# A change to a kernel

A Trainium2 kernel in raw Bass for eight cores. Each change is traced through the code before it is run; then its result is given, and at the end why.

## The inputs

From the reference program:

~~~python
kernel_name = 'mk_flamingo_gated_d1_seqx_r4_f24a72'
~~~

The reference program's inputs, by name, type and shape, before any split over the cores:

~~~text
x: float32 [32, 128, 512]
ctx_1024: float32 [32, 128, 256]
fside_BxSx2_0: float32 [32, 128, 2]
g_xattn: float32 [1]
g_ffn: float32 [1]
L0_xattn_Wq: float32 [512, 512]
L0_xattn_Wkv: float32 [256, 1024]
L0_xattn_Wout: float32 [512, 512]
L0_xattn_bout: float32 [512]
L0_ffn_w1: float32 [2048, 512]
L0_ffn_b1: float32 [2048]
L0_ffn_ln_g: float32 [2048]
L0_ffn_ln_b: float32 [2048]
L0_ffn_w2: float32 [512, 2048]
L0_ffn_b2: float32 [512]
~~~

## The kernel

This version passes the check below. Parts that the changes do not touch are left out, as marked.

~~~python
from contextlib import ExitStack
import numpy as np
import concourse.bass as bass
from concourse import mybir
F32 = mybir.dt.float32
F32R = mybir.dt.float32r
BF16 = mybir.dt.bfloat16
F16 = mybir.dt.float16
U32 = mybir.dt.uint32
ALU = mybir.AluOpType
ACT = mybir.ActivationFunctionType
AX_X = mybir.AxisListType.X
AX_XY = mybir.AxisListType.XY
P = 128
HEADS = 32
EPS = 1e-5
CLIP = 1e-5
QMAX = 127.0
ROUND = 1.5 * 2.0 ** 23
# ... lines 20 to 26 stand in the diff
HIGH_BITS = 0xFFFFF000
EXPONENT = 0x7F800000
def at_least(eng, sem, value):
    if value > 0:
        eng.wait_ge(sem, value)
class Steps:
    def __init__(self, eng, sem, base):
        self.eng, self.sem, self.count = eng, sem, base
    def then(self, ins):
        self.count += 1
        ins.then_inc(self.sem, 1)
        self.eng.wait_ge(self.sem, self.count)
def some(steps, n):
    for _ in range(n):
        if next(steps, 0) == 0:
            return
def build(nc, x, ctxT, pos, g_xattn, g_ffn, Wq, Wkv, Wout, bout, w1T_in, b1, ln_g, ln_b, w2T_in, b2, out):
    NT, S, D = x.shape
    KC = ctxT.shape[2]
    F = ln_g.shape[0]
    HD = D // HEADS
    assert S == P and HD == 16 and D == 512
    KD, KF = D // P, F // P
# ... lines 50 to 53 left out
    PAIRS = HEADS // 2
    NOC = 4
# ... lines 56 to 58 left out
    SOFTMAX_SCALE = float(1.0 / np.sqrt(np.float32(HD)))
    with ExitStack() as keep:
        def sb(name, shape, dt=F32):
            return keep.enter_context(nc.sbuf_tensor(name, shape, dt))
        def sem(name):
            return keep.enter_context(nc.semaphore(name))
        identf, identb, identh = sb("identf", [P, P]), sb("identb", [P, P], BF16), sb("identh", [P, P], F16)
        ones = sb("ones", [P, P])
        sel = sb("sel", [P, HEADS], BF16)
        neg_half, minus_round = sb("neg_half", [P, 1]), sb("minus_round", [P, 1])
        is_lo, not_lo = sb("is_lo", [P, 1]), sb("not_lo", [P, 1])
        w1T, w2T = sb("w1T", [P, KD, F], BF16), sb("w2T", [P, KF, D], BF16)
        Wq_sb, Wkv_sb, Wo_sb = sb("Wq_sb", [P, KD, D]), sb("Wkv_sb", [P, KC, 2 * D]), sb("Wo_sb", [P, KD, D])
        b1s = sb("b1s", [P, 512], F32R)
        bout_row, b2_row = sb("bout_row", [P, D]), sb("b2_row", [P, D])
        gates, tgate = sb("gates", [P, 2]), sb("tgate", [P, 2])
        wsum, sw, inv_sw = sb("wsum", [P, 2 * NW]), sb("sw", [P, 2]), sb("inv_sw", [P, 2])
        dq2_row = sb("dq2_row", [P, 1])
        posT = sb("posT", [P, NT, AXES])
# ... lines 78 to 86 stand in the diff
        neg_mu1, rs1 = sb("neg_mu1", [P, NT]), sb("rs1", [P, NT])
        xn_mem = sb("xn_mem", [P, 2, D])
        xn = [xn_mem[:, n, :] for n in range(2)]
        xT, aT, cT = sb("xT", [P, KD, P]), sb("aT", [P, KD, P]), sb("cT", [P, NT, KC, P])
        QT, KT = ([sb(f"{name}{n}", [P, PAIRS, P], F16) for n in range(2)] for name in ("QT", "KT"))
        v_sb = [sb(f"v_sb{n}", [P, HEADS, 2 * HD]) for n in range(2)]
        neg_max, nm, mT = sb("neg_max", [P, HEADS]), sb("nm", [P, 2, 2, HEADS], BF16), sb("mT", [P, P], BF16)
# ... lines 94 to 100 stand in the diff
        f2 = {n: sb(f"f2_{n}", [P, NT]) for n in ("sum", "neg_mu", "var", "rstd", "ms", "rms", "clip", "scale",
                                                  "mul", "dq")}
        amax2, ssq2 = sb("amax2", [P, NT, 2]), sb("ssq2", [P, NT, 2])
        x1n = sb("x1n", [P, D])
        b1f, b1h = sb("b1f", [P, D]), x1n
# ... lines 106 to 109 left out
        pv_mem = sb("pv_mem", [P, 4, D])
        zqT_mem = sb("zqT_mem", [P, NT * KC * P])
        stage = [sb(f"stage{n}", [P, CW]) for n in range(2 * NW - 1)]
        rope_c = [rope_mem[:, n, :] for n in range(2)]
        rope_s = [rope_mem[:, 2 + n, :] for n in range(2)]
        roped = rope_c
        halves = [halves_mem[:, 2 * n:2 * n + 2, :].rearrange("p c n -> p (c n)").bitcast(F16)
                  .rearrange("p (h s d) -> p h s d", h=HEADS, s=4) for n in range(2)]
        HI, LO = (slice(0, 3, 2), slice(0, 2)), (1, 2)
# ... lines 119 to 128 left out
        banks = keep.enter_context(nc.psum_tensor("bank", [P, 8, 512], F32))
        bank = [banks[:, n, :] for n in range(8)]
        bS, bO, bR = bank[0:2], bank[2:4], bank[4:8]
        shifted_octet, score_octet = banks[:, 0:2, :], banks[:, 5:7, :]
# ... lines 133 to 151 stand in the diff
        s_ln1, s_rs1, s_xn, s_xb = sem("s_ln1"), sem("s_rs1"), sem("s_xn"), sem("s_xb")
        s_xTp, s_xT = sem("s_xTp"), sem("s_xT")
        s_q, s_k, s_v = sem("s_q"), sem("s_k"), sem("s_v")
        s_rope, s_roped, s_qhi, s_qlo = sem("s_rope"), sem("s_roped"), sem("s_qhi"), sem("s_qlo")
        s_stk, s_stc, s_vs = sem("s_stk"), [sem("s_stc_act"), sem("s_stc_dve")], sem("s_vs")
        s_S, s_max, s_nm, s_mTp, s_mT = (sem(n) for n in ("s_S", "s_max", "s_nm", "s_mTp", "s_mT"))
        s_ST, s_exp, s_PV, s_oT, s_oq = (sem(n) for n in ("s_ST", "s_exp", "s_PV", "s_oT", "s_oq"))
        s_rden, s_norm, s_aTp, s_aT = (sem(n) for n in ("s_rden", "s_norm", "s_aTp", "s_aT"))
        s_o, s_x1 = sem("s_o"), sem("s_x1")
        s_ln2, s_rs2, s_x1n, s_amax1, s_q1, s_inv, s_hi3 = (sem(n) for n in ("s_ln2", "s_rs2", "s_x1n", "s_amax1",
                                                                            "s_q1", "s_inv", "s_hi3"))
        s_xq, s_xqTp, s_xqT, s_r3T, s_xb2 = (sem(n) for n in ("s_xq", "s_xqTp", "s_xqT", "s_r3T", "s_xb2"))
        s_h, s_silu, s_gelu, s_mu3, s_var3, s_rs3 = (sem(n) for n in ("s_h", "s_silu", "s_gelu", "s_mu3", "s_var3",
                                                                     "s_rs3"))
        s_z1, s_z, s_amax3, s_ssq, s_rms3, s_qz, s_dq2 = (sem(n) for n in ("s_z1", "s_z", "s_amax3", "s_ssq", "s_rms3",
                                                                          "s_qz", "s_dq2"))
        s_inv_sw = sem("s_inv_sw")
        s_zq, s_zqTp, s_zqT, s_y, s_out = ([sem("s_zq_pool"), sem("s_zq_dve")], sem("s_zqTp"), [sem("s_zqT_act"), sem("s_zqT_dve")],
                                           sem("s_y"), sem("s_out"))
        STK = 4
        BY_ACT = (0, 1, 3, 4, 5, 7)
# ... lines 173 to 178 stand in the diff
            m = (q - NW) * (KF // NW)
            return w2T[:, m:m + KF // NW, :].rearrange("p c n -> p (c n)")
        def integers(t, first, n):
            return t[:, first:first + n].bitcast(F16)[:, 0:2 * n:2]
        def lane(t, n):
            return t[:, n:n + 1]
        with nc.Block() as block:
# ... lines 186 to 194 stand in the diff
                    sp.dma_start(rows[:, t, :], x[t, :, :]).then_inc(s_x[t], 16)
                sp.dma_start(raw[0], w1T_in[:, 0, :]).then_inc(s_load[0], 16)
                sp.dma_start(gates[:, 0:1], g_xattn.partition_broadcast(P)).then_inc(s_gates, 16)
                sp.dma_start(gates[:, 1:2], g_ffn.partition_broadcast(P)).then_inc(s_gates, 16)
                for q in range(1, NW):
                    sp.dma_start(raw[q], w1T_in[:, q, :]).then_inc(s_load[q], 16)
                sp.dma_start(bout_row[:, :], bout.partition_broadcast(P)).then_inc(s_bout, 16)
                sp.dma_start(b2_row[:, :], b2.partition_broadcast(P)).then_inc(s_bout, 16)
                sp.wait_ge(s_b1z, 1)
# ... lines 204 to 206 left out
                sp.dma_start(Wo_sb[:, :, :], Wout).then_inc(s_mat[2], 16)
                for q in range(NW, 2 * NW):
                    sp.dma_start(raw[q], w2T_in[:, q - NW, :]).then_inc(s_load[q], 16)
# ... lines 210 to 217 left out
            def _(pe):
                def product(dst, lhsT, W, cols, signal):
                    chunks = len(lhsT)
                    for c in range(chunks):
                        ins = pe.matmul(dst, lhsT[c], W[:, c, cols], start=(c == 0), stop=(c == chunks - 1))
                        if c == chunks - 1:
                            ins.then_inc(signal, 1)
                        yield
                def rows_transposed(t):
                    pe.wait_ge(s_xn, t + 1)
                    at_least(pe, s_xT, t)
                    if t == 2:
                        pe.wait_ge(s_mT, 1)
                    if t == 3:
                        pe.wait_ge(s_scale, 1)
                    for j in range(KD):
                        ins = pe.transpose(bR[0][:, P * j:P * j + P], xn[t % 2][:, P * j:P * j + P], identf[:, :])
# ... lines 235 to 240 stand in the diff
                    if t == 3:
                        pe.wait_ge(s_rope, 5)
                    yield from product(q_bank[t][:, :], [xT[:, c, :] for c in range(KD)], Wq_sb, slice(0, D), s_q)
                def keys(t):
                    pe.wait_ge(s_mat[1], 16)
                    pe.wait_ge(s_ctx, 16)
                    if t > 1:
                        pe.wait_ge(s_max, NOC * t)
                    yield from product(k_bank[t][:, :], [cT[:, t, c, :] for c in range(KC)], Wkv_sb, slice(0, D), s_k)
                def values(t):
# ... lines 251 to 290 stand in the diff
                    pe.wait_ge(s_nm, 2 * t + 2)
                    pe.wait_ge(s_xT, min(t + 2, NT))
                    if t == 1:
# ... lines 294 to 296 left out
                    pe.transpose(bR[0][:, :].bitcast(BF16)[:, 0:P],
                                 nm[:, :, :, :].rearrange("p a b h -> p (a b h)"), identb[:, :]).then_inc(s_mTp, 1)
                def shifted(t, j):
# ... lines 300 to 306 stand in the diff
                            head = slice(64 * i, 64 * i + 64)
                            pe.matmul(bS[i][:, P * p:P * p + P], KT[t % 2][head, 4 * j + p, :],
                                      QT[t % 2][head, 4 * j + p, :], start=True, stop=False)
                        for i in range(2):
                            head, n = slice(64 * i, 64 * i + 64), 8 * j + 4 * i + p
                            ins = pe.matmul(bS[i][:, P * p:P * p + P], sel[head, n:n + 1].broadcast_to([64, P]),
                                            mT[head, :], start=False, stop=True)
                    ins.then_inc(s_ST, 1)
                def weighted_values(t, j):
                    pe.wait_ge(s_exp, t * NOC + j + 1)
                    if j == 0:
                        pe.wait_ge(s_vs, t + 1)
                        at_least(pe, s_norm, t)
                        if t == 0:
                            pe.wait_ge(s_rope, 3)
# ... lines 322 to 326 left out
                    for i in range(2):
                        k = 2 * j + i
                        for p in range(4):
                            ins = pe.matmul(bO[k // 4][32 * p:32 * p + 32, P * (k % 4):P * (k % 4) + P],
# ... lines 331 to 333 left out
                def tokens_back(t, half):
                    pe.wait_ge(s_oT, 2 * t + half + 1)
                    for j in range(4):
                        ins = pe.transpose(bO[half][:, P * j:P * j + P], oT[half][:, P * j:P * j + P], identf[:, :])
                    ins.then_inc(s_oq, 1)
                def attention_transposed(t):
                    pe.wait_ge(s_norm, t + 1)
                    for j in range(KD):
                        ins = pe.transpose(bO[1][:, P * j:P * j + P], attn[:, P * j:P * j + P], identf[:, :])
# ... lines 343 to 353 left out
                def quantised_row(t):
# ... lines 355 to 361 left out
                    src = integers(x1n, 0, D)
# ... lines 363 to 367 left out
                def hidden(t):
                    for n in range(NF):
# ... lines 370 to 386 left out
                        for kc in range(KD):
                            ins = pe.matmul(dst[:, :], xqT[:, t, kc, :], w1T[:, kc, 512 * n:512 * n + 512],
# ... lines 389 to 391 left out
                def hidden_rows(t, half):
# ... lines 393 to 395 left out
                    for j in range(8):
                        m = 8 * half + j
                        ins = pe.transpose(bO[half][:, :].bitcast(F16)[:, P * j:P * j + P],
                                           integers(z[t], P * m, P), identh[:, :])
                    ins.then_inc(s_zqTp, 1)
                def ffn_out(t, half):
# ... lines 402 to 406 left out
                    for m in range(8 * half, 8 * half + 8):
                        ins = pe.matmul(bS[t % 2][:, :], zqT[:, m, :], w2T[:, m, :], start=(m == 0),
                                        stop=(m == KF - 1))
                    if half == 1:
                        ins.then_inc(s_y, 1)
                def awake(times, where):
                    for _ in range(times):
                        pe.matmul(where[:, 0:P], identf[:, :], identf[:, :], start=True, stop=True)
# ... lines 415 to 440 stand in the diff
                    values_next = values(r)
                    outp = out_projection(b - 1) if b else iter(())
                    queries_next = queries(n)
# ... lines 444 to 476 left out
                    keys_next = keys(n)
# ... lines 478 to 543 left out
                for t in range(NT):
# ... lines 545 to 547 left out
                    else:
                        awake(6, bS[1])
                    hidden_rows(t, 0)
                    hidden_rows(t, 1)
                    if t > 1:
                        awake(3, bR[0])
                    ffn_out(t, 0)
# ... lines 555 to 562 stand in the diff
                    act.activation(abs_junk[BY_ACT.index(q) % 2], raw[q], ACT.Abs,
                                   accum_out=wsum[:, q:q + 1]).then_inc(s_wsum[1], 1)
                def ternary(q):
# ... lines 566 to 572 left out
                def rows_out(t):
                    act.wait_ge(s_xTp, t + 1)
                    at_least(act, s_q, t)
                    act.activation(xT[:, :, :].rearrange("p c n -> p (c n)"), bR[0][:, :],
# ... lines 577 to 583 stand in the diff
                                   .broadcast_to([P, HEADS, 2, HD]), ACT.Copy).then_inc(s_qhi, 1)
                def values(t):
                    act.wait_ge(s_v, t + 1)
                    act.wait_ge(s_one, 2)
                    at_least(act, s_PV, NOC * (t - 1))
                    act.activation(v_sb[t % 2][:, :, 0:HD], v_bank[t][:, :].rearrange("p (h d) -> p h d", d=HD),
                                   ACT.Copy).then_inc(s_vs, 1)
                def stack_out(t, n):
# ... lines 592 to 598 stand in the diff
                    act.activation(probs[j % 2], shifted_octet, ACT.Exp,
                                   scale=e_scale[:, t:t + 1]).then_inc(s_exp, 1)
                def values_out(t, half):
                    act.wait_ge(s_PV, t * NOC + 2 * half + 2)
                    at_least(act, s_oq, 2 * (t - 1) + half + 1)
                    act.activation(oT[half], bO[half][:, :], ACT.Copy).then_inc(s_oT, 1)
                def attention_out(t):
                    act.wait_ge(s_aTp, t + 1)
                    at_least(act, s_o, t)
                    act.activation(aT[:, :, :].rearrange("p c n -> p (c n)"), bO[1][:, :],
                                   ACT.Copy).then_inc(s_aT, 1)
# ... lines 610 to 615 left out
                def gelu(t):
                    act.wait_ge(s_silu, NF * (t + 1))
                    act.activation(hid[t], hid[t], ACT.Gelu,
                                   accum_out=lane(f2["sum"], t)).then_inc(s_gelu, 1)
# ... lines 620 to 627 left out
                def variance(t):
                    act.wait_ge(s_mu3, t + 1)
                    junk_free()
                    act.activation(junk, hid[t], ACT.Square, bias=lane(f2["neg_mu"], t),
                                   accum_out=lane(f2["var"], t)).then_inc(s_var3, 1)
                    junk_uses["variance"] += 1
                def squares(t):
                    for half in range(2):
# ... lines 636 to 638 left out
                        act.activation(junk[:, HF * half:HF * half + HF], z[t][:, HF * half:HF * half + HF],
                                       ACT.Square, accum_out=ssq2[:, t, half:half + 1]).then_inc(s_ssq, 1)
                    junk_uses["squares"] += 2
                def integers_out(t):
                    act.wait_ge(s_zqTp, 2 * t + 1)
                    at_least(act, s_y, t)
                    act.activation(zqT[:, 0:8, :].rearrange("p c n -> p (c n)"), bO[0][:, :].bitcast(F16), ACT.Copy,
                                   bias=-F16_BASE).then_inc(s_zqT[0], 1)
                def silu_row(t):
                    for n in range(NF):
# ... lines 649 to 666 stand in the diff
                chunk_sum(1)
                chunk_sum(3)
                for b in range(NT - 2):
# ... lines 670 to 749 left out
            def _(pool):
# ... lines 751 to 753 left out
                def rounded(q):
# ... lines 755 to 759 left out
                    pool.tensor_scalar(whole_numbers[q], raw[q], lane(sw, q // NW), ROUND, ALU.mult,
                                       ALU.add).then_inc(s_round, 1)
# ... lines 762 to 765 left out
                def plus_bout(t):
                    pool.wait_ge(s_xn, t + 1)
                    pool.wait_ge(s_gbias, 1)
                    pool.tensor_tensor(rows[:, t, :], rows[:, t, :], bout_row[:, :], ALU.add).then_inc(s_xb, 1)
                def rotated(t, n):
                    pool.wait_ge(s_rope, 2 * t + n + 1)
# ... lines 772 to 778 stand in the diff
                def ffn_norms(t):
                    step = Steps(pool, s_rs2, RS2_STEPS * t)
                    pool.wait_ge(s_ln2, 2 * t + 2)
                    var, rstd, ms = mv2[:, t, 1:2], lane(f1["rstd"], t), lane(f1["ms"], t)
                    step.then(pool.tensor_scalar(lane(f1["neg_mu"], t), mv2[:, t, 0:1], -1.0, 1.0, ALU.mult, ALU.mult))
# ... lines 784 to 816 left out
                for n in range(2):
                    pool.memset(v_sb[n][:, :, HD:2 * HD], 1.0).then_inc(s_one, 1)
                pool.wait_ge(s_consts, 5)
# ... lines 820 to 825 left out
                deviations(0, 1)
                normalised(0)
                for n in range(2):
# ... lines 829 to 838 stand in the diff
                rotated(1, 1)
                low_half(1, 0)
                low_half(1, 1)
# ... lines 842 to 885 left out
            def _(dve):
                def chunk_sum(q):
                    dve.wait_ge(s_load[q], 16)
                    dve.tensor_reduce(wsum[:, q:q + 1], raw[q], AX_X, ALU.add,
                                      apply_absolute_value=True).then_inc(s_wsum[0], 1)
                def scale(n):
                    dve.wait_ge(s_tot, n + 1)
                    dve.tensor_reduce(lane(inv_sw, n), bR[0][:, 0:NW], AX_X, ALU.add).then_inc(s_inv_sw, 1)
# ... lines 894 to 897 left out
                    dve.reciprocal(lane(sw, n), lane(inv_sw, n)).then_inc(s_scale, 1)
                def rotate(t, n):
                    src, cs, sn, ready = ((q_bank[t], cs_q, sn_q, s_q), (k_bank[t], cs_k, sn_k, s_k))[n]
# ... lines 901 to 907 stand in the diff
                    dve.tensor_tensor(view(rope_s[n]), view(src[:, :])[:, :, :, ::-1],
                                      sn[:, t, :, :].unsqueeze(1).broadcast_to([P, HEADS, NANG, 2]),
                                      ALU.mult).then_inc(s_rope, 1)
                def stack_out(t, n):
# ... lines 912 to 922 stand in the diff
                    dve.wait_ge(s_max, NOC * (t + 1))
                    dve.tensor_copy(nm[:, :, 0, :], twice).then_inc(s_nm, 1)
                    dve.wait_ge(s_nm, 2 * t + 1)
                    dve.tensor_tensor(nm[:, :, 1, :], twice, nm[:, :, 0, :], ALU.subtract).then_inc(s_nm, 1)
                def maxima_out(t):
                    dve.wait_ge(s_mTp, t + 1)
                    at_least(dve, s_ST, NOC * t)
                    dve.tensor_copy(mT[:, :], bR[0][:, :].bitcast(BF16)[:, 0:P]).then_inc(s_mT, 1)
                def normalise(t):
# ... lines 932 to 936 left out
                    for half in range(2):
                        dve.wait_ge(s_rden, 2 * t + half + 1)
                        for o in range(2):
                            src = bO[half][:, :].rearrange("p (j o q e) -> p j o q e", j=2, o=2, q=4)[:, :, o, :, 0:HD]
# ... lines 941 to 944 left out
                            ins = dve.tensor_tensor(dst, src, den.unsqueeze(3).broadcast_to([P, 2, 4, HD]), ALU.mult)
# ... lines 946 to 956 left out
                def row_factors(t):
# ... lines 958 to 977 left out
                    dve.tensor_tensor(parts[:, :, 1], inv_dq.broadcast_to([P, NF]), parts[:, :, 0],
                                      ALU.subtract).then_inc(s_inv, 1)
                def row_integers_out(t):
                    dve.wait_ge(s_xqTp, t + 1)
                    dve.tensor_scalar(xqT[:, t, :, :].rearrange("p c n -> p (c n)"),
                                      bQ[t][:, :].bitcast(F16)[:, 0:KD * P], F16_BASE, None,
                                      ALU.subtract).then_inc(s_xqT, 1)
                    dve.tensor_copy(r3T[:, t, :], bQ[t][:, 256:256 + P]).then_inc(s_r3T, 1)
                def centred(t):
# ... lines 987 to 993 stand in the diff
                        dve.wait_ge(s_PV, NOC * NT)
                    if t == 3:
                        dve.wait_ge(s_tern, 2 * NW)
                    zt = z[t]
                    dve.scalar_tensor_tensor(zt[:, :], hid[t], lane(f2["neg_mu"], t), g_row[:, :], ALU.add,
# ... lines 999 to 1009 left out
                def normed_maxima(t):
                    zt = z[t]
                    for half in range(2):
                        dve.wait_ge(s_z, 2 * t + half + 1)
                        dve.tensor_reduce(amax2[:, t, half:half + 1], zt[:, HF * half:HF * half + HF], AX_X, ALU.max,
                                          apply_absolute_value=True).then_inc(s_amax3, 1)
# ... lines 1016 to 1032 left out
                def result(t):
# ... lines 1034 to 1036 left out
                    dve.scalar_tensor_tensor(rows[:, t, :], bS[t % 2][:, :], lane(f2["dq"], t), rows[:, t, :],
                                             ALU.mult, ALU.add).then_inc(s_out, 1)
                dve.memset(ones[:, :], 1.0).then_inc(s_consts, 1)
                dve.memset(neg_half[:, :], -0.5).then_inc(s_consts, 1)
                dve.memset(minus_round[:, :], -ROUND).then_inc(s_consts, 1)
# ... lines 1042 to 1044 left out
                dve.tensor_copy(identb[:, :], identf[:, :]).then_inc(s_consts, 1)
                dve.tensor_copy(identh[:, :], identf[:, :]).then_inc(s_consts, 1)
                dve.wait_ge(s_consts, 5)
                def statistics(t):
                    dve.wait_ge(s_x[t], 16)
# ... lines 1050 to 1067 stand in the diff
                        trig.then(dve.tensor_scalar(turn[:, :, :], ang[:, :, :], turns, ROUND, ALU.mult, ALU.add))
                    else:
                        trig.then(dve.tensor_scalar(turn[:, :, :], ang[:, :, :], shift, turns, ALU.add, ALU.mult))
                        trig.then(dve.tensor_scalar(turn[:, :, :], turn[:, :, :], ROUND, None, ALU.add))
                    trig.then(dve.tensor_scalar(turn[:, :, :], turn[:, :, :], ROUND, None, ALU.subtract))
                    trig.then(dve.scalar_tensor_tensor(dst[:, :, :], turn[:, :, :], -TWO_PI_HI, ang[:, :, :],
                                                       ALU.mult, ALU.add))
                    trig.then(dve.scalar_tensor_tensor(dst[:, :, :], turn[:, :, :], -TWO_PI_LO, dst[:, :, :],
                                                       ALU.mult, ALU.add))
                    if shift != 0.0:
                        trig.then(dve.tensor_scalar(dst[:, :, :], dst[:, :, :], shift, None, ALU.add))
# ... lines 1079 to 1108 stand in the diff
                dve.tensor_tensor(sn_k[:, :, :, :].rearrange("p t f e -> p t (f e)"),
                                  sinT[:, :, :, :].rearrange("p t f e -> p t (f e)"),
                                  c_rec[:, :].unsqueeze(2).broadcast_to([P, NT, 2 * NANG]),
                                  ALU.mult).then_inc(s_cs, 1)
# ... lines 1113 to 1122 stand in the diff
                for j in range(NOC):
                    maximum(0, j)
                maxima_cut(0)
# ... lines 1126 to 1211 left out
def kernel(x, ctx_1024, fside_BxSx2_0, g_xattn, g_ffn, L0_xattn_Wq, L0_xattn_Wkv, L0_xattn_Wout, L0_xattn_bout,
# ... lines 1213 to 1215 left out
    B, S, D = x.shape
    NT = B // CORES
    DC, F = ctx_1024.shape[2], L0_ffn_w1.shape[0]
# ... lines 1219 to 1231 left out
    for core in range(CORES):
# ... lines 1233 to 1246 left out
~~~

## The check

Each version is built for the chip and then run in the instruction-level simulator with its race detector on. The run must end, and the outputs must be finite and agree with the reference within bounds. A version can fail by a data race, a semaphore race, a deadlock, NaN or inf, wrong values, a read of memory that it has not written, or a refusal by the build. The simulator fills memory that was never written with NaN and refuses most reads of bytes that still belong to an earlier tile. The race detector takes semaphore waits and drains, with what follows from them, as order. Queue order serves between TensorE's matmuls and transposes, except in the row-tile case below; on another engine it does not order a compute instruction's write after an earlier compute instruction's read, whatever the distance. It also counts as data races, when nothing orders them, two engines on one PSUM bank and 32-partition quadrant, reads included; two matmuls from different row tiles of one tiling mode into one bank and quadrant; and two Pool instructions in which different Q7 cores both read or both write the same 16 partitions, the cores being counted from each operand's start partition. A wait on an engine's compute instruction covers its earlier compute instructions. Most reads of SBUF or PSUM bytes last written under another tensor's name are refused, padding included.

## Change 1, to the kernel above

~~~diff
--- before.py
+++ after.py
@@ -20,7 +20,7 @@
 F16_BASE = 1536.0
 ROUND_F16 = ROUND + 0x6600
 TINY = 1e-18
-RANGE = 16.0
+RANGE_Q, RANGE_K = 2048.0, 32768.0
 ROPE_BASE = 10000.0
 TWO_PI_HI = 6.28125
 TWO_PI_LO = 2.0 * np.pi - 6.28125
@@ -78,9 +78,8 @@
         cosT, sinT = sb("cosT", [P, NT, NANG]), sb("sinT", [P, NT, NANG, 2])
         cs_q, sn_q = sb("cs_q", [P, NT, NANG]), sb("sn_q", [P, NT, NANG, 2])
         cs_k, sn_k = sb("cs_k", [P, NT, NANG]), sb("sn_k", [P, NT, NANG, 2])
-        big, big_pow = (sb(n, [P, 2 + NT]) for n in ("big", "big_pow"))
-        big_rec, q_unscale = sb("big_rec", [P, 2 + NT]), sb("q_unscale", [P, 1])
-        big_top = sb("big_top", [P, 1])
+        top, ssq, norm_pow = sb("top", [P, NT + 1]), sb("ssq", [P, NT + 3]), sb("norm_pow", [P, 2 + NT])
+        norm_rec, q_unscale = sb("norm_rec", [P, 2 + NT]), sb("q_unscale", [P, 1])
         c_pow, c_rec, e_scale = sb("c_pow", [P, NT]), sb("c_rec", [P, NT]), sb("e_scale", [P, NT])
         rows = sb("rows", [P, NT, D])
         st1, mv1 = sb("st1", [P, NT, 6]), sb("mv1", [P, NT, 2])
@@ -94,7 +93,7 @@
         rden, attn = sb("rden", [P, HEADS]), sb("attn", [P, D])
         ang, turn, red, redc = (attn[:, NT * NANG * n:NT * NANG * (n + 1)].rearrange("p (t a) -> p t a", t=NT)
                                 for n in range(4))
-        table_probe = sb("table_probe", [P, 1])
+        table_probe = sb("table_probe", [P, 2])
         st2, mv2 = sb("st2", [P, NT, 6]), sb("mv2", [P, NT, 2])
         f1 = {n: sb(f"f1_{n}", [P, NT]) for n in ("neg_mu", "rstd", "amax", "ms", "rms", "clip", "scale", "mul",
                                                   "dq", "inv_dq")}
@@ -133,19 +132,24 @@
         q_bank, k_bank, v_bank = [bR[1], bO[0], bR[3], bR[3]], [bR[2], bO[1], bR[1], bR[1]], [bR[3], bR[2], bR[2], bR[2]]
         bQ, bH = [bR[3], bR[0], bS[0], bS[1]], [bR[2], bR[3], bR[0], bR[1]]
         o_bank = [bO[1], bO[1], bR[1], bO[1]]
-        NB = 2 + NT
-        big_rows, big_all = bS[0], bS[1]
+        stk_bank = [[bS[0], bS[1], bR[1], bR[2]]] + [[bR[1], bR[2], bR[1], bR[2]]] * (NT - 1)
+        first_octets = [score_octet, shifted_octet, score_octet, shifted_octet]
+        NN = 2 + NT
+        norm_all = bS[1]
+        square_junk = [pv_mem[:, n, :].bitcast(BF16) for n in range(2)]
         s_pos, s_ctx, s_gates, s_bout, s_b1 = (sem(n) for n in ("s_pos", "s_ctx", "s_gates", "s_bout", "s_b1"))
         s_rows = [sem("s_row_g"), sem("s_row_b")]
         s_x = [sem(f"s_xload{t}") for t in range(NT)]
         s_mat = [sem(f"s_mat_{n}") for n in ("q", "k", "o", "v")]
+        s_wq2 = sem("s_wq2")
         s_load = [sem(f"s_load{q}") for q in range(2 * NW)]
         s_store = sem("s_store")
         s_ident, s_consts, s_sel, s_trigstep, s_red, s_trig = (sem(n) for n in ("s_ident", "s_consts", "s_sel",
                                                                                "s_trigstep", "s_red", "s_trig"))
         s_b1z, s_b1step, s_b1f, s_b1s = sem("s_b1z"), sem("s_b1step"), sem("s_b1f"), sem("s_b1s")
-        s_big, s_bigT, s_bigtop, s_bigall, s_tab, s_cs = (sem(n) for n in ("s_big", "s_bigT", "s_bigtop", "s_bigall",
-                                                                          "s_tab", "s_cs"))
+        s_top, s_ssq_act, s_ssq_dve, s_norms, s_tab, s_cs = (sem(n) for n in ("s_top", "s_ssq_act", "s_ssq_dve",
+                                                                             "s_norms", "s_tab", "s_cs"))
+        s_roped_k0, s_klo0, s_root = sem("s_roped_k0"), sem("s_klo0"), sem("s_root")
         s_wsum = [sem("s_wsum_dve"), sem("s_wsum_act")]
         s_tot, s_scale, s_round, s_tern = sem("s_tot"), sem("s_scale"), sem("s_round"), sem("s_tern")
         s_gbias, s_zero, s_one = sem("s_gbias"), sem("s_zero"), sem("s_one")
@@ -173,6 +177,16 @@
         def wait_sum(eng, q):
             act = q in BY_ACT
             eng.wait_ge(s_wsum[act], sum((p in BY_ACT) == act for p in range(q + 1)))
+        def wait_roped(eng, t, n):
+            if (t, n) == (0, 1):
+                eng.wait_ge(s_roped_k0, 1)
+            else:
+                eng.wait_ge(s_roped, 2 * t + n if t else 1)
+        def wait_low(eng, t, n):
+            if (t, n) == (0, 1):
+                eng.wait_ge(s_klo0, 1)
+            else:
+                eng.wait_ge(s_qlo, 2 * t + n if t else 1)
         def ternary_place(q):
             if q < NW:
                 return w1T[:, q, :]
@@ -186,9 +200,8 @@
             @block.sync
             def _(sp):
                 sp.dma_start(rows[:, 0, :], x[0, :, :]).then_inc(s_x[0], 16)
-                sp.dma_start(Wq_sb[:, :, :], Wq).then_inc(s_mat[0], 16)
-                sp.dma_start(cT[:, :, :, :], ctxT).then_inc(s_ctx, 16)
-                sp.dma_start(Wkv_sb[:, :, 0:D], Wkv[:, :, 0:D]).then_inc(s_mat[1], 16)
+                sp.dma_start(Wq_sb[:, 0:2, :], Wq[:, 0:2, :]).then_inc(s_mat[0], 16)
+                sp.dma_start(Wq_sb[:, 2:4, :], Wq[:, 2:4, :]).then_inc(s_wq2, 16)
                 sp.dma_start(rows[:, 1, :], x[1, :, :]).then_inc(s_x[1], 16)
                 sp.dma_start(Wkv_sb[:, :, D:2 * D], Wkv[:, :, D:2 * D]).then_inc(s_mat[3], 16)
                 for t in range(2, NT):
@@ -235,6 +248,8 @@
                     ins.then_inc(s_xTp, 1)
                 def queries(t):
                     pe.wait_ge(s_mat[0], 16)
+                    if t > 0:
+                        pe.wait_ge(s_wq2, 16)
                     pe.wait_ge(s_xT, t + 1)
                     if t == 2:
                         pe.wait_ge(s_vs, 1)
@@ -251,40 +266,46 @@
                     pe.wait_ge(s_mat[3], 16)
                     at_least(pe, s_max, NOC * t)
                     yield from product(v_bank[t][:, :], [cT[:, t, c, :] for c in range(KC)], Wkv_sb, slice(D, 2 * D), s_v)
-                def maxima_of_weights_transposed():
-                    pe.wait_ge(s_big, 3)
-                    pe.transpose(big_rows[0:NB, 0:P], big[:, :], identf[:, :]).then_inc(s_bigT, 1)
-                def maxima_of_weights_everywhere():
-                    pe.wait_ge(s_bigtop, 1)
-                    pe.matmul(big_all[:, 0:NB], big_top[0:NB, 0:1].broadcast_to([NB, P]), identf[0:NB, 0:NB],
-                              start=True, stop=True).then_inc(s_bigall, 1)
+                def norms_everywhere():
+                    pe.wait_ge(s_ssq_act, 2)
+                    pe.wait_ge(s_ssq_dve, 1)
+                    pe.wait_ge(s_consts, 5)
+                    pe.matmul(norm_all[:, 0:NN], ones[:, :], ssq[:, 0:NN], start=True, stop=False)
+                    pe.matmul(norm_all[:, 0:1], ones[:, :], ssq[:, NN:NN + 1], start=False,
+                              stop=True).then_inc(s_norms, 1)
                 def stack_chunk(t, n):
                     pe.wait_ge(s_qhi, 2 * t + n // 2 + 1)
-                    pe.wait_ge(s_qlo, 2 * t + n // 2 + 1)
-                    if n == 0:
+                    wait_low(pe, t, n // 2)
+                    if t == 0:
+                        pe.wait_ge(s_rope, 2)
+                        if n == 1:
+                            pe.wait_ge(s_tab, 1)
+                    elif n == 0:
                         pe.wait_ge(s_rope, 2 * t + 2)
                         at_least(pe, s_max, NOC * t)
                     elif n == 1:
                         pe.wait_ge(s_rope, 2 * t + 2)
-                        if t > 0:
-                            pe.wait_ge(s_vs, t + 1)
+                        pe.wait_ge(s_vs, t + 1)
                     else:
                         pe.wait_ge(s_stc[n % 2], 2 * t + 1)
                     for m in range(8):
                         pair = 8 * (n % 2) + m
                         src = halves[n // 2][:, 2 * pair:2 * pair + 2, :, :].rearrange("p h s d -> p (h s d)")
-                        ins = pe.transpose(bR[1 + n % 2][:, :].bitcast(F16)[:, P * m:P * m + P], src, identh[:, :])
+                        ins = pe.transpose(stk_bank[t][n][:, :].bitcast(F16)[:, P * m:P * m + P], src, identh[:, :])
                     ins.then_inc(s_stk, 1)
                 def score(t, j):
                     if j == 0:
                         pe.wait_ge(s_stc[0], 2 * t + 2)
                         pe.wait_ge(s_stc[1], 2 * t + 2)
+                    elif t == 0:
+                        at_least(pe, s_max, j - 1)
                     else:
                         pe.wait_ge(s_max, t * NOC + j)
+                    octet = first_octets[j] if t == 0 else score_octet
                     for p in range(4):
                         for i in range(2):
                             head = slice(64 * i, 64 * i + 64)
-                            ins = pe.matmul(bR[1 + i][:, P * p:P * p + P], QT[t % 2][head, 4 * j + p, :],
+                            ins = pe.matmul(octet[:, i, P * p:P * p + P], QT[t % 2][head, 4 * j + p, :],
                                             KT[t % 2][head, 4 * j + p, :], start=True, stop=True)
                     ins.then_inc(s_S, 1)
                 def maxima_transposed(t):
@@ -300,7 +321,8 @@
                     if j == 0:
                         pe.wait_ge(s_mT, t + 1)
                     if t == 0 and j == 0:
-                        pe.wait_ge(s_tab, 4)
+                        pe.wait_ge(s_sel, 3)
+                        pe.wait_ge(s_max, NOC)
                     at_least(pe, s_exp, t * NOC + j)
                     for p in range(4):
                         for i in range(2):
@@ -415,26 +437,28 @@
                 pe.wait_ge(s_ident, 2)
                 pe.wait_ge(s_consts, 5)
                 rows_transposed(0)
-                some(queries(0), KD)
-                keys_next = keys(0)
+                some(keys(0), 99)
+                queries_next = queries(0)
+                some(queries_next, 2)
+                pe.wait_ge(s_wq2, 16)
+                some(queries_next, 1)
+                norms_everywhere()
+                some(queries_next, 99)
+                rows_transposed(1)
+                some(values(0), 99)
+                queries_next = queries(1)
+                some(queries_next, 3)
+                for n in range(4):
+                    stack_chunk(0, n)
+                score(0, 0)
+                score(0, 1)
+                some(queries_next, 99)
+                keys_next = keys(1)
+                score(0, 2)
                 some(keys_next, 1)
-                maxima_of_weights_transposed()
-                maxima_of_weights_everywhere()
+                score(0, 3)
                 some(keys_next, 99)
-                some(values(0), 99)
-                rows_transposed(1)
-                some(queries(1), 99)
-                stack_chunk(0, 0)
-                stack_chunk(0, 1)
-                keys_next = keys(1)
-                some(keys_next, 1)
-                stack_chunk(0, 2)
-                some(keys_next, 99)
-                stack_chunk(0, 3)
-                awake(4, bS[0])
-                for j in range(NOC):
-                    score(0, j)
-                    awake(4 if j < 3 else 8, bS[0])
+                awake(6, bR[3])
                 maxima_transposed(0)
                 for b in range(NT - 2):
                     r, n = b + 1, b + 2
@@ -555,8 +579,8 @@
                     ffn_out(t, 1)
             @block.scalar
             def _(act):
-                def fetch_table(func):
-                    act.activation(table_probe[:, :], neg_half[:, :], func)
+                def fetch_table(func, n):
+                    act.activation(table_probe[:, n:n + 1], neg_half[:, :], func)
                 def chunk_sum(q):
                     act.wait_ge(s_load[q], 16)
                     at_least(act, s_wsum[1], BY_ACT.index(q) - 1)
@@ -577,7 +601,7 @@
                                    ACT.Copy).then_inc(s_xT, 1)
                 def high_half(t, n):
                     act.wait_ge(s_zero, 2)
-                    act.wait_ge(s_roped, 2 * t + n + 1)
+                    wait_roped(act, t, n)
                     at_least(act, s_stk, STK * (t - 1) + 2 * n + 2)
                     act.activation(halves[n][:, :, HI[n], :],
                                    roped[n].rearrange("p (h d) -> p h d", d=HD).unsqueeze(2)
@@ -592,7 +616,7 @@
                     act.wait_ge(s_stk, STK * t + n + 1)
                     at_least(act, s_ST, NOC * (t - 1))
                     act.activation((QT if n < 2 else KT)[t % 2][:, 0:8, :].rearrange("p c n -> p (c n)"),
-                                   bR[1][:, :].bitcast(F16), ACT.Copy).then_inc(s_stc[0], 1)
+                                   stk_bank[t][n][:, :].bitcast(F16), ACT.Copy).then_inc(s_stc[0], 1)
                 def exponential(t, j):
                     act.wait_ge(s_ST, t * NOC + j + 1)
                     at_least(act, s_PV, t * NOC + j - 1)
@@ -649,18 +673,28 @@
                         silu(t, n)
                 with nc.allow_non_contiguous_dma("two positions a token"):
                     act.dma_start(posT[:, :, :], pos).then_inc(s_pos, 16)
+                act.dma_start(Wkv_sb[:, :, 0:D], Wkv[:, :, 0:D]).then_inc(s_mat[1], 16)
+                act.dma_start(cT[:, :, :, :], ctxT).then_inc(s_ctx, 16)
+                act.wait_ge(s_consts, 5)
+                fetch_table(ACT.Sin, 0)
                 rows_out(0)
+                act.wait_ge(s_mat[1], 16)
+                act.activation(square_junk[0].rearrange("p (c n) -> p c n", c=KC), Wkv_sb[:, :, 0:D], ACT.Square,
+                               accum_out=ssq[:, 1:2]).then_inc(s_ssq_act, 1)
                 act.wait_ge(s_red, 1)
                 act.activation(sinT[:, :, :, 1], red[:, :, :], ACT.Sin).then_inc(s_trig, 1)
                 act.activation(sinT[:, :, :, 0], red[:, :, :], ACT.Sin, scale=-1.0).then_inc(s_trig, 1)
                 act.activation(cosT[:, :, :], redc[:, :, :], ACT.Sin).then_inc(s_trig, 1)
-                fetch_table(ACT.Exp)
-                values(0)
+                act.wait_ge(s_mat[0], 16)
+                act.activation(square_junk[1].rearrange("p (c n) -> p c n", c=2), Wq_sb[:, 0:2, :], ACT.Square,
+                               accum_out=ssq[:, 0:1]).then_inc(s_ssq_act, 1)
+                fetch_table(ACT.Exp, 1)
                 rows_out(1)
                 high_half(0, 0)
                 high_half(0, 1)
                 stack_out(0, 0)
                 stack_out(0, 2)
+                values(0)
                 act.wait_ge(s_gates, 16 * 2)
                 act.activation(tgate[:, :], gates[:, :], ACT.Tanh).then_inc(s_trig, 1)
                 chunk_sum(0)
@@ -772,7 +806,7 @@
                     pool.tensor_tensor(roped[n], rope_c[n], rope_s[n], ALU.add).then_inc(s_roped, 1)
                 def low_half(t, n):
                     pool.wait_ge(s_qhi, 2 * t + n + 1)
-                    pool.wait_ge(s_roped, 2 * t + n + 1)
+                    wait_roped(pool, t, n)
                     pool.tensor_tensor(halves[n][:, :, LO[n], :], roped[n].rearrange("p (h d) -> p h d", d=HD),
                                        halves[n][:, :, 0, :], ALU.subtract).then_inc(s_qlo, 1)
                 RS2_STEPS, RMS3_STEPS = 7, 3
@@ -829,10 +863,11 @@
                     pool.memset(halves[n][:, :, 3, :], 0.0).then_inc(s_zero, 1)
                 deviations(1, 2)
                 normalised(1)
+                pool.wait_ge(s_tab, 1)
+                pool.tensor_tensor(norm_rec[:, :], norm_pow[:, :], neg_half[:, :].broadcast_to([P, NN]),
+                                   ALU.pow).then_inc(s_root, 1)
                 rotated(0, 0)
-                rotated(0, 1)
                 low_half(0, 0)
-                low_half(0, 1)
                 deviations(2, 3)
                 normalised(2)
                 rotated(1, 0)
@@ -901,7 +936,8 @@
                     def view(row):
                         return row.rearrange("p (h f e) -> p h f e", f=NANG, e=2)
                     dve.wait_ge(ready, t + 1)
-                    at_least(dve, s_qlo, 2 * (t - 1) + n + 1)
+                    if t > 0:
+                        wait_low(dve, t - 1, n)
                     dve.tensor_tensor(view(rope_c[n]), view(src[:, :]),
                                       cs[:, t, :].unsqueeze(1).unsqueeze(3).broadcast_to([P, HEADS, NANG, 2]),
                                       ALU.mult)
@@ -912,11 +948,12 @@
                     dve.wait_ge(s_stk, STK * t + n + 1)
                     at_least(dve, s_ST, NOC * (t - 1))
                     dve.tensor_copy((QT if n < 2 else KT)[t % 2][:, 8:16, :].rearrange("p c n -> p (c n)"),
-                                    bR[2][:, :].bitcast(F16)).then_inc(s_stc[1], 1)
+                                    stk_bank[t][n][:, :].bitcast(F16)).then_inc(s_stc[1], 1)
                 def maximum(t, j):
                     dve.wait_ge(s_S, t * NOC + j + 1)
                     dve.tensor_reduce(neg_max[:, 8 * j:8 * j + 8],
-                                      score_octet.rearrange("p i (a n) -> p (i a) n", n=P),
+                                      (first_octets[j] if t == 0 else score_octet)
+                                      .rearrange("p i (a n) -> p (i a) n", n=P),
                                       AX_X, ALU.max, negate=True).then_inc(s_max, 1)
                 def maxima_cut(t):
                     twice = neg_max[:, :].unsqueeze(1).broadcast_to([P, 2, HEADS])
@@ -987,7 +1024,7 @@
                     dve.wait_ge(s_mu3, t + 1)
                     if t == 0:
                         dve.wait_ge(s_rows[0], 16)
-                        dve.wait_ge(s_qlo, 2 * NT)
+                        wait_low(dve, NT - 1, 1)
                     if t == 1:
                         dve.wait_ge(s_stk, STK * NT)
                     if t == 2:
@@ -1050,18 +1087,12 @@
                     step = Steps(dve, s_ln1, 2 * t)
                     step.then(dve.bn_stats(st1[:, t, :], rows[:, t, :]))
                     dve.bn_aggr(mv1[:, t, :], st1[:, t, :]).then_inc(s_ln1, 1)
+                statistics(0)
                 dve.wait_ge(s_pos, 16)
                 trig = Steps(dve, s_trigstep, 0)
                 for j in range(HALF):
                     freq = float(np.float32(ROPE_BASE) ** np.float32(-j / HALF))
                     trig.then(dve.tensor_scalar(ang[:, :, j::HALF], posT[:, :, :], freq, None, ALU.mult))
-                pick = Steps(dve, s_sel, 0)
-                pick.then(dve.tensor_tensor(sel[:, :], identb[:, 0:32], identb[:, 32:64], ALU.add))
-                pick.then(dve.tensor_tensor(sel[:, :], sel[:, :], identb[:, 64:96], ALU.add))
-                pick.then(dve.tensor_tensor(sel[:, :], sel[:, :], identb[:, 96:128], ALU.add))
-                pick.then(dve.tensor_copy(is_lo[:, :], sel[:, 2:3]))
-                pick.then(dve.tensor_scalar(not_lo[:, :], sel[:, 2:3], -1.0, 1.0, ALU.mult, ALU.add))
-                statistics(0)
                 turns = float(1 / (2 * np.pi))
                 for shift, dst in ((0.0, red), (float(np.pi / 2), redc)):
                     if shift == 0.0:
@@ -1079,30 +1110,29 @@
                     lim = 3.1415925
                     trig.then(dve.tensor_scalar(dst[:, :, :], dst[:, :, :], lim, -lim, ALU.min, ALU.max))
                 dve.sem_inc(s_red, 1)
-                dve.wait_ge(s_mat[0], 16)
-                dve.tensor_reduce(big[:, 0:1], Wq_sb[:, :, :], AX_XY, ALU.max,
-                                  apply_absolute_value=True).then_inc(s_big, 1)
                 dve.wait_ge(s_ctx, 16)
-                dve.tensor_reduce(big[:, 2:2 + NT], cT[:, :, :, :].rearrange("p t c n -> p t (c n)"), AX_X, ALU.max,
-                                  apply_absolute_value=True).then_inc(s_big, 1)
-                dve.wait_ge(s_mat[1], 16)
-                dve.tensor_reduce(big[:, 1:2], Wkv_sb[:, :, 0:D], AX_XY, ALU.max,
-                                  apply_absolute_value=True).then_inc(s_big, 1)
-                dve.wait_ge(s_bigT, 1)
-                dve.tensor_reduce(big_top[0:NB, :], big_rows[0:NB, 0:P], AX_X, ALU.max).then_inc(s_bigtop, 1)
+                dve.tensor_reduce(top[:, 0:NT], cT[:, :, :, :].rearrange("p t c n -> p t (c n)"), AX_X, ALU.max,
+                                  apply_absolute_value=True).then_inc(s_top, 1)
+                dve.wait_ge(s_wq2, 16)
+                dve.tensor_reduce(top[:, NT:NT + 1], Wq_sb[:, 2:4, :], AX_XY, ALU.max,
+                                  apply_absolute_value=True).then_inc(s_top, 1)
+                dve.wait_ge(s_top, 2)
+                dve.scalar_tensor_tensor(ssq[:, 2:NT + 3], top[:, :], 2.0 * D, top[:, :], ALU.mult,
+                                         ALU.mult).then_inc(s_ssq_dve, 1)
                 statistics(1)
                 tab = Steps(dve, s_tab, 0)
-                dve.wait_ge(s_bigall, 1)
-                tab.then(dve.tensor_scalar(big_pow[:, :], big_all[:, 0:NB], TINY, None, ALU.max))
-                tab.then(dve.tensor_single_scalar(big_pow[:, :].bitcast(U32), big_pow[:, :].bitcast(U32), EXPONENT,
+                dve.wait_ge(s_norms, 1)
+                tab.then(dve.tensor_scalar(norm_pow[:, :], norm_all[:, 0:NN], TINY * TINY, None, ALU.max))
+                dve.wait_ge(s_root, 1)
+                tab.then(dve.tensor_single_scalar(norm_rec[:, :].bitcast(U32), norm_rec[:, :].bitcast(U32), EXPONENT,
                                                   ALU.bitwise_and))
-                tab.then(dve.reciprocal(big_rec[:, :], big_pow[:, :]))
+                tab.then(dve.reciprocal(norm_pow[:, :], norm_rec[:, :]))
                 dve.wait_ge(s_trig, 3)
-                dve.tensor_scalar(cs_q[:, :, :], cosT[:, :, :], big_rec[:, 0:1], RANGE, ALU.mult,
+                dve.tensor_scalar(cs_q[:, :, :], cosT[:, :, :], norm_rec[:, 0:1], RANGE_Q, ALU.mult,
                                   ALU.mult).then_inc(s_cs, 1)
-                dve.tensor_scalar(sn_q[:, :, :, :], sinT[:, :, :, :], big_rec[:, 0:1], RANGE, ALU.mult,
+                dve.tensor_scalar(sn_q[:, :, :, :], sinT[:, :, :, :], norm_rec[:, 0:1], RANGE_Q, ALU.mult,
                                   ALU.mult).then_inc(s_cs, 1)
-                tab.then(dve.tensor_scalar(c_rec[:, :], big_rec[:, 2:2 + NT], big_rec[:, 1:2], RANGE, ALU.mult,
+                tab.then(dve.tensor_scalar(c_rec[:, :], norm_rec[:, 2:2 + NT], norm_rec[:, 1:2], RANGE_K, ALU.mult,
                                            ALU.mult))
                 dve.tensor_tensor(cs_k[:, :, :], cosT[:, :, :],
                                   c_rec[:, :].unsqueeze(2).broadcast_to([P, NT, NANG]), ALU.mult).then_inc(s_cs, 1)
@@ -1113,10 +1143,22 @@
                 dve.wait_ge(s_cs, 4)
                 rotate(0, 0)
                 rotate(0, 1)
-                tab.then(dve.tensor_scalar(c_pow[:, :], big_pow[:, 2:2 + NT], big_pow[:, 1:2], None, ALU.mult))
-                tab.then(dve.tensor_scalar(q_unscale[:, :], big_pow[:, 0:1], SOFTMAX_SCALE / (RANGE * RANGE), None,
+                dve.wait_ge(s_rope, 2)
+                dve.tensor_tensor(roped[1], rope_c[1], rope_s[1], ALU.add).then_inc(s_roped_k0, 1)
+                tab.then(dve.tensor_scalar(c_pow[:, :], norm_pow[:, 2:2 + NT], norm_pow[:, 1:2], None, ALU.mult))
+                tab.then(dve.tensor_scalar(q_unscale[:, :], norm_pow[:, 0:1], SOFTMAX_SCALE / (RANGE_Q * RANGE_K), None,
                                            ALU.mult))
                 tab.then(dve.tensor_scalar(e_scale[:, :], c_pow[:, :], q_unscale[:, 0:1], None, ALU.mult))
+                dve.wait_ge(s_qhi, 2)
+                dve.wait_ge(s_roped_k0, 1)
+                dve.tensor_tensor(halves[1][:, :, LO[1], :], roped[1].rearrange("p (h d) -> p h d", d=HD),
+                                  halves[1][:, :, 0, :], ALU.subtract).then_inc(s_klo0, 1)
+                pick = Steps(dve, s_sel, 0)
+                pick.then(dve.tensor_tensor(sel[:, :], identb[:, 0:32], identb[:, 32:64], ALU.add))
+                pick.then(dve.tensor_tensor(sel[:, :], sel[:, :], identb[:, 64:96], ALU.add))
+                pick.then(dve.tensor_tensor(sel[:, :], sel[:, :], identb[:, 96:128], ALU.add))
+                pick.then(dve.tensor_copy(is_lo[:, :], sel[:, 2:3]))
+                pick.then(dve.tensor_scalar(not_lo[:, :], sel[:, 2:3], -1.0, 1.0, ALU.mult, ALU.add))
                 statistics(2)
                 stack_out(0, 1)
                 stack_out(0, 3)
~~~

### Trace

1. The hunks, in order.
 - Constants: `RANGE` becomes `RANGE_Q`, `RANGE_K`.
 - Buffers: `big*` go out. `top` (NT+1 columns), `ssq` (NT+3), `norm_pow` and `norm_rec` (NT+2) come in; `table_probe` has two columns.
 - PSUM names: `stk_bank`, `first_octets`, `norm_all` = bS[1]. `square_junk` lies over `pv_mem`.
 - Semaphores: `s_wq2`, `s_top`, `s_ssq_act`, `s_ssq_dve`, `s_norms`, `s_roped_k0`, `s_klo0`, `s_root`. Helpers `wait_roped`, `wait_low`.
 - SP: Wq split in two; the Wkv key half and ctx move to the ACT queue.
 - PE: `queries`, `norms_everywhere`, `stack_chunk`, `score`, `shifted`, and the whole prologue, with `awake(6, bR[3])` in place of the `bS[0]` fillers.
 - ACT: Sin prefetch, two Square sums, `values(0)` moved behind `stack_out(0, 2)`.
 - Pool: a pow for the root; `rotated(0, 1)` and `low_half(0, 1)` removed.
 - DVE: bounds, tables, the key rotation add, key low half and `sel` picks moved.

2. Shapes. NT = 4, so `top` has 5 columns and `ssq[:, 2:NT + 3]` is columns 2..6, also 5. NN = 6, so `ssq[:, NN:NN + 1]` is column 6, in range. ACT writes columns 0 and 1. All 7 are written before PE waits for `s_ssq_act` 2 and `s_ssq_dve` 1. The second matmul, with start False, adds into column 0, whose bit the first one set. A junk slice has 512 fp32 words, or 1024 bf16, which matches `Wq_sb[:, 0:2, :]` and matches Wkv when KC = 2. KC's value is in no printed line. `zqT_mem` with NT*KC*P words holds 16 chunks of 128 bf16 exactly at KC = 2, which agrees. The other users of `pv_mem` are left out.

3. Scaling. Is fp16 overflow possible? The masked `norm_rec` is a power of two no larger than 1/norm. A normalised row has norm at most about 22.6, so a rotated q is at most 22.6 × 2048 = 46341, below 65504. The second Wq half is bounded by 2·D = 1024 elements times the squared maximum. A key is at most 32768 by the product of norms. `e_scale` multiplies back with `norm_pow`, the exact reciprocal powers. Values are sound.

4. Root chain. DVE raises `s_tab` to 1; Pool reads `norm_pow`, writes `norm_rec`, raises `s_root`; DVE waits on it before masking and before overwriting `norm_pow`. Pool needs `normalised(1)` first, and `statistics(1)` precedes DVE's wait on `s_norms`. No cycle. The steps still count 1 to 7.

5. Counts without Pool's (0,1). `s_roped` and `s_qlo` reach 1 after (0,0), 2 after (1,0), 3 after (1,1), and 7 after (3,1). The helpers ask for 2t+n: 2, 3, 7, and 1 for (0,0). For (0,1) the DVE semaphores serve. DVE's low half waits for `s_qhi` 2 and `s_roped_k0` 1. Pool's later write of that half waits for `s_qhi` 4, for which ACT waited `s_stk` 4, behind PE's `wait_low(0,1)`. Ordered.

6. Prologue progress. `keys(0)` needs loads only. `queries(0)` needs `s_xT` 1. `norms_everywhere` needs ACT's two squares, which need `s_red` and loads. `rows_out(1)` comes before `high_half(0, 0)`. `stack_chunk(0, 2)` needs `s_klo0`, which needs only high halves and the rope. DVE's `stack_out(0, 1)` comes after `s_klo0`. No deadlock appears.

7. Stacking banks. Chunk 0 writes bS[0]. Chunk 1 writes bS[1] after `pe.wait_ge(s_tab, 1)`, so DVE's read of `norm_all` is over. Chunks 2 and 3 write bR[1] and bR[2], the q and k banks of row 0, after `s_rope` 2. Closed.

8. Scores. `score(0,0)` writes banks 5 and 6 after both `s_stc` reach 2. `score(0,1)` writes bS[0:2], whose stack reads are covered by those waits. `score(0,2)` waits `s_max` 1, `score(0,3)` waits `s_max` 2, each being the reader of its octet. `queries(1)` goes to bO[0], `keys(1)` to bO[1]. Clean.

9. `awake(6, bR[3])`. It is only `pe.matmul(where[:, 0:P], ..., start=True, stop=True)`, with no wait. Who last used bR[3]? `v_bank[0]` is bR[3]: `values(0)` on PE wrote it, and ACT's `values(0)` reads it with `act.activation(v_sb[t % 2][:, :, 0:HD], v_bank[t]...).then_inc(s_vs, 1)`. Does PE know by then that this read is done?

10. PE's waits before it, one by one. The last ACT ones are `s_qhi` 2 and `s_stc[0]` 2. The latter is signalled by `stack_out(0, 2)`, and ACT now issues `stack_out(0, 0)`, `stack_out(0, 2)`, then `values(0)`. So it covers everything up to just before the read. In `stack_chunk` the wait `pe.wait_ge(s_vs, t + 1)` now stands only in the branch for t > 0. `queries` waits on `s_vs` only at t == 2. `keys(1)` waits on loads only, and the scores on `s_max` 1 and 2.

11. Could DVE carry it? Before `maximum(0, j)` DVE waits for `s_trig` 3, `s_qhi` 2, `s_x`, `s_stk` and `s_S`; all its ACT waits precede `values(0)`. Pool's `s_root` and `s_qlo` 1 also come from earlier ACT work. Nothing links `s_vs` to PE before `awake`. The previous order had ACT's `values(0)` ahead of the stack outs and the filler on bS[0].

12. The access overlaps: `where[:, 0:P]` is columns 0..127 of bR[3], on all partitions, which ACT reads as values. Even disjoint columns would collide: the Trainium skill's PSUM page states that two engines on one bank × quadrant must be kept apart, and that semaphores should guard by bank.

13. Remaining places. The `sel` picks finish before `s_sel` 3, which `shifted(0,0)` waits for, and `s_max` 4 protects the bS octet. The two `table_probe` columns keep the prefetches apart. These hold.

14. Weighing. The one fault found is PE's filler write into bR[3] with no order against ACT's read of row 0's values. It is missing from every schedule's ordering, so the detector should report it whatever the timing; wrong values would only follow from it. The forecast is a data race.

Verdict before the run: it fails with a data race (chance of passing: 5 in 100).

### Result

The version failed with a data race.

~~~text
PsumBankConflict: PSUM bank conflict (core 0): PE WRITE(bank) and the earlier Activation READ(bank) both use PSUM bank 7, partitions 0-31, and nothing orders them: the earlier instruction is Activation instruction #17 and engine PE is only synchronized with Activation instructions through #16.
Prior Instruction I-1489 : ACT Activation wait:S[s_one]>=2 out=[dt.float32@v_sb0_set:[[1024, 128], [32, 32], [1, 16]]] in=[dt.float32@bank_set+3584:[[4096, 128], [1, 512]], 0, 1, 0] func=ActivationFunctionType.Copy  update:S[s_vs]++1
Current Instruction I-216 :  PE Matmult out=[dt.float32@bank_set+3584:[[4096, 128], [1, 128]]] in=[dt.float32@identf_set:[[128, 128], [1, 128]], dt.float32@identf_set:[[128, 128], [1, 128]]] start_tensor_calc=True stop_tensor_calc=True tile_size=(128, 128) tile_position=(0, 0) 
~~~

## Trying a fix

Steps 9 to 12 found this. Bank 7 is `bR[3]`; Activation #17 is `values(0)`, raising `s_vs` to 1, while PE knows only #16, which fits `stack_out(0, 2)`. PE needs `s_vs` 1 before the filler; waiting also orders later `bR[3]` writes.

~~~diff
--- before.py
+++ after.py
@@ -459,4 +459,5 @@
                 score(0, 3)
                 some(keys_next, 99)
+                pe.wait_ge(s_vs, 1)
                 awake(6, bR[3])
                 maxima_transposed(0)
~~~

Only ACT's `values` raises `s_vs`, so count 1 means row 0's read of bank 7 is over. That read needs `s_v` 1, from PE's earlier `values(0)`, and `s_one` 2, from Pool's first memsets, so no cycle arises. No count or space changes. The remaining risk is a second fault, likely around the left-out users of `pv_mem`, over which `square_junk` lies. The printed hazards otherwise close, so a pass is the likelier outcome. Chance of passing: 83 in 100.

The patched version passed the check.

The run confirms that PE's wait for `s_vs` 1 closes the reported conflict and that no other fault shows in the simulator; the patched version was not run on a chip. The patch cures the fault. It gives up the overlap of the six fillers, and of `maxima_transposed(0)` behind them, with ACT's `values(0)`; a filler bank whose last reader PE has already waited for would need no such wait. The forecast's worry over `pv_mem` rested on left-out lines.

## Why change 1 failed

The rule is the message's and the PSUM page's of the Trainium skill: two engines on one bank and quadrant need an order. Before the change ACT ran `values(0)` ahead of its stack outs, so PE's stack waits covered the read, and the fillers went to `bS[0]`. On a chip an overlap raises `PSUM_COLLISION` and corrupts the reader's data, and a filler landing before the read would overwrite 128 columns of the values.

The trace in hindsight. The forecast was right. Steps 9 to 12 decided it, and they hold. Step 2 inferred KC = 2 from a printed size and left the other users of `pv_mem` open. The patched version keeps all that code, so its pass shows no fault there in the simulator, nor in the scaling and progress of steps 3 and 6.

To carry over. When a reader of a PSUM bank is moved later on its engine, or a filler matmul is pointed at another bank, check that PE's waits, direct or through another engine, cover the last reader in each bank and quadrant that it writes, not merely the instruction before that reader.
